# Re-laying the stacked Q and K operands of both attentions: 96 interleaved rows plus four shift rows, whole-tile stores per group, and strided K loads

A Trainium2 kernel in raw Bass, reviewed for correctness before it was run.

## The reference

~~~python
import numpy as np
import jax
import jax.numpy as jnp
def _softmax(x, axis=-1):
    return jax.nn.softmax(x, axis=axis)
def _gelu(x):
    return jax.nn.gelu(x, approximate=True)
def _silu(x):
    return jax.nn.silu(x)
def _sigmoid(x):
    return jax.nn.sigmoid(x)
def _layernorm(x, axis=-1, eps=1e-05):
    m = jnp.mean(x, axis=axis, keepdims=True)
    v = jnp.var(x, axis=axis, keepdims=True)
    return (x - m) / jnp.sqrt(v + eps)
def _scatter_add(tgt, idx, src, axis=0):
    return tgt.at[idx].add(src)
def _segment_sum(src, seg, n):
    return jax.ops.segment_sum(src, seg, n)
kernel_name = 'mk_decoder_preln_d1_seqx_r8_babda7'
def setup_inputs(seed: int=0):
    np.random.seed(seed)
    _w = jnp.asarray
    def _rec_inputs():
        import jax
        import jax.numpy as jnp
        _rk = jax.random.key(seed)
        x = -0.0002928 + 1 * jax.random.normal(jax.random.fold_in(_rk, 1), (16, 128, 128), jnp.float32)
        _lenS = 128 - jax.random.randint(jax.random.fold_in(_rk, 7), (16,), 0, max(1, 128 // 4) + 1, jnp.int32)
        _lenS2 = 128 - jax.random.randint(jax.random.fold_in(_rk, 8), (16,), 0, max(1, 128 // 4) + 1, jnp.int32)
        _ctx_1024P = jax.random.normal(jax.random.fold_in(_rk, 11), (16, 16, 128), jnp.float32)
        _ctx_1024c = jax.random.dirichlet(jax.random.fold_in(_rk, 511), 0.3 * jnp.ones((16,), jnp.float32), (16, 128))
        _ctx_1024t = jnp.einsum('bsk,bkd->bsd', _ctx_1024c, _ctx_1024P)
        _ctx_1024t = _ctx_1024t * jax.lax.rsqrt(jnp.mean(jnp.square(_ctx_1024t)) + 1e-12) * 0.953939
        ctx_1024 = -1.39393e-06 + 0.999914 * (_ctx_1024t + 0.3 * jax.random.normal(jax.random.fold_in(_rk, 611), (16, 128, 128), jnp.float32))
        return (x, ctx_1024)
    x, ctx_1024 = _rec_inputs()
    def _L0_attn_setup():
        import jax, jax.numpy as jnp
        import numpy as np
        NUM_HEADS = 16
        def _rope_tables(seq_len, head_dim, dtype):
            pos = jnp.arange(seq_len, dtype=jnp.float32)
            inv = jnp.power(10000.0, -2.0 * jnp.arange(head_dim // 2, dtype=jnp.float32) / head_dim)
            ang = pos[:, None] * inv[None, :]
            cos = jnp.repeat(jnp.cos(ang), 2, axis=-1).astype(dtype)
            sin = jnp.repeat(jnp.sin(ang), 2, axis=-1).astype(dtype)
            return (cos[None, None], sin[None, None])
        def _rotate_half_interleaved(x):
            x2 = jnp.stack([-x[..., 1::2], x[..., ::2]], axis=-1)
            return x2.reshape(x.shape)
        key = jax.random.key(seed)
        k0, k1, k2, k3 = jax.random.split(key, 4)
        B, N, C = (2, 256, 128)
        s = 1.0 / np.sqrt(C)
        return {'x': jax.random.normal(k0, (B, N, C), dtype=jnp.float32), 'Wq': jax.random.normal(k1, (C, C), dtype=jnp.float32) * s, 'Wk': jax.random.normal(k2, (C, C), dtype=jnp.float32) * s, 'Wv': jax.random.normal(k3, (C, C), dtype=jnp.float32) * s}
    _L0_attn_all = _L0_attn_setup()
    _L0_attn_in = {k: v for k, v in _L0_attn_all.items() if k in ('Wq', 'Wk', 'Wv')}
    del _L0_attn_all
    def _L0_xattn_setup():
        import jax, jax.numpy as jnp
        import numpy as np
        D_MODEL = 128
        NUM_HEADS = 16
        HEAD_DIM = D_MODEL // NUM_HEADS
        key = jax.random.key(seed)
        ks = jax.random.split(key, 11)
        B, S, D = (2, 256, D_MODEL)
        s = 1.0 / np.sqrt(D)
        inp = {'query': jax.random.normal(ks[0], (B, S, D), jnp.float32), 'key': jax.random.normal(ks[1], (B, S, D), jnp.float32), 'value': jax.random.normal(ks[2], (B, S, D), jnp.float32), 'Wq': jax.random.normal(ks[3], (D, D), jnp.float32) * s, 'bq': jnp.zeros((D,), jnp.float32), 'Wk': jax.random.normal(ks[4], (D, D), jnp.float32) * s, 'bk': jnp.zeros((D,), jnp.float32), 'Wv': jax.random.normal(ks[5], (D, D), jnp.float32) * s, 'bv': jnp.zeros((D,), jnp.float32), 'Wo': jax.random.normal(ks[6], (D, D), jnp.float32) * s, 'bo': jnp.zeros((D,), jnp.float32)}
        return inp
    _L0_xattn_all = _L0_xattn_setup()
    _L0_xattn_in = {k: v for k, v in _L0_xattn_all.items() if k in ('Wq', 'bq', 'Wk', 'bk', 'Wv', 'bv', 'Wo', 'bo')}
    del _L0_xattn_all
    def _L0_ffn_setup():
        import jax, jax.numpy as jnp
        import numpy as np
        K_TOP = 2
        key = jax.random.key(seed)
        k1, k2, k3 = jax.random.split(key, 3)
        B, S, H, E = (4, 256, 128, 8)
        hidden_states = jax.random.normal(k1, (B, S, H), dtype=jnp.float32)
        router_w = jax.random.normal(k2, (E, H), dtype=jnp.float32) * 0.02
        expert_weights = jax.random.normal(k3, (E, H, H), dtype=jnp.float32) * 0.02
        return {'hidden_states': hidden_states, 'router_w': router_w, 'expert_weights': expert_weights}
    _L0_ffn_all = _L0_ffn_setup()
    _L0_ffn_in = {k: v for k, v in _L0_ffn_all.items() if k in ('router_w', 'expert_weights')}
    del _L0_ffn_all
    return {'x': x, 'ctx_1024': ctx_1024, 'L0_attn_Wq': _L0_attn_in['Wq'], 'L0_attn_Wk': _L0_attn_in['Wk'], 'L0_attn_Wv': _L0_attn_in['Wv'], 'L0_xattn_Wq': _L0_xattn_in['Wq'], 'L0_xattn_bq': _L0_xattn_in['bq'], 'L0_xattn_Wk': _L0_xattn_in['Wk'], 'L0_xattn_bk': _L0_xattn_in['bk'], 'L0_xattn_Wv': _L0_xattn_in['Wv'], 'L0_xattn_bv': _L0_xattn_in['bv'], 'L0_xattn_Wo': _L0_xattn_in['Wo'], 'L0_xattn_bo': _L0_xattn_in['bo'], 'L0_ffn_router_w': _L0_ffn_in['router_w'], 'L0_ffn_expert_weights': _L0_ffn_in['expert_weights']}
def reference(x, ctx_1024, L0_attn_Wq, L0_attn_Wk, L0_attn_Wv, L0_xattn_Wq, L0_xattn_bq, L0_xattn_Wk, L0_xattn_bk, L0_xattn_Wv, L0_xattn_bv, L0_xattn_Wo, L0_xattn_bo, L0_ffn_router_w, L0_ffn_expert_weights):
    import jax
    import jax.numpy as jnp
    def _L0_attn_ref(x, Wq, Wk, Wv):
        import jax, jax.numpy as jnp
        import numpy as np
        NUM_HEADS = 16
        def _rope_tables(seq_len, head_dim, dtype):
            pos = jnp.arange(seq_len, dtype=jnp.float32)
            inv = jnp.power(10000.0, -2.0 * jnp.arange(head_dim // 2, dtype=jnp.float32) / head_dim)
            ang = pos[:, None] * inv[None, :]
            cos = jnp.repeat(jnp.cos(ang), 2, axis=-1).astype(dtype)
            sin = jnp.repeat(jnp.sin(ang), 2, axis=-1).astype(dtype)
            return (cos[None, None], sin[None, None])
        def _rotate_half_interleaved(x):
            x2 = jnp.stack([-x[..., 1::2], x[..., ::2]], axis=-1)
            return x2.reshape(x.shape)
        B, N, C = x.shape
        H = NUM_HEADS
        D = C // H
        scale = D ** (-0.5)
        def heads(y):
            return y.reshape(B, N, H, D).transpose(0, 2, 1, 3)
        q = heads(x @ Wq.T)
        k = heads(x @ Wk.T)
        v = heads(x @ Wv.T)
        cos, sin = _rope_tables(N, D, x.dtype)
        q = q * cos + _rotate_half_interleaved(q) * sin
        k = k * cos + _rotate_half_interleaved(k) * sin
        attn = jnp.einsum('bhnd,bhmd->bhnm', q, k) * scale
        attn = jax.nn.softmax(attn, axis=-1)
        out = jnp.einsum('bhnm,bhmd->bhnd', attn, v)
        return out.transpose(0, 2, 1, 3).reshape(B, N, C)
    def _L0_xattn_ref(query, key, value, Wq, bq, Wk, bk, Wv, bv, Wo, bo):
        import jax, jax.numpy as jnp
        import numpy as np
        D_MODEL = 128
        NUM_HEADS = 16
        HEAD_DIM = D_MODEL // NUM_HEADS
        B, S, D = query.shape
        H, Hd = (NUM_HEADS, HEAD_DIM)
        Q = (query @ Wq.T + bq).reshape(B, S, H, Hd).transpose(0, 2, 1, 3)
        K = (key @ Wk.T + bk).reshape(B, S, H, Hd).transpose(0, 2, 1, 3)
        V = (value @ Wv.T + bv).reshape(B, S, H, Hd).transpose(0, 2, 1, 3)
        scale = 1.0 / jnp.sqrt(jnp.asarray(Hd, Q.dtype))
        scores = jnp.einsum('bhqd,bhkd->bhqk', Q, K) * scale
        attn = jax.nn.softmax(scores, axis=-1)
        out = jnp.einsum('bhqk,bhkd->bhqd', attn, V)
        out = out.transpose(0, 2, 1, 3).reshape(B, S, D)
        return out @ Wo.T + bo
    def _L0_ffn_ref(hidden_states, router_w, expert_weights):
        import jax, jax.numpy as jnp
        import numpy as np
        K_TOP = 2
        B, S, H = hidden_states.shape
        x = hidden_states.reshape(-1, H)
        logits = x @ router_w.T
        probs = jax.nn.softmax(logits, axis=-1)
        topk_vals, topk_idx = jax.lax.top_k(probs, K_TOP)
        topk_w = topk_vals / (topk_vals.sum(-1, keepdims=True) + 1e-06)
        expert_out = jnp.einsum('nh,eho->eno', x, expert_weights)
        combined = jnp.take_along_axis(expert_out.transpose(1, 0, 2), topk_idx[:, :, None], axis=1)
        combined = combined.transpose(1, 0, 2)
        remap_bias = jnp.take_along_axis(probs, topk_idx, axis=1).T[:, :, None]
        weights = topk_w.T[:, :, None]
        out = ((combined + remap_bias) * weights).sum(axis=0)
        return out.reshape(B, S, H)
    x = x + _L0_attn_ref(_layernorm(x, axis=-1), L0_attn_Wq, L0_attn_Wk, L0_attn_Wv)
    x = x + _L0_xattn_ref(_layernorm(x, axis=-1), ctx_1024, ctx_1024, L0_xattn_Wq, L0_xattn_bq, L0_xattn_Wk, L0_xattn_bk, L0_xattn_Wv, L0_xattn_bv, L0_xattn_Wo, L0_xattn_bo)
    x = x + _L0_ffn_ref(_layernorm(x, axis=-1), L0_ffn_router_w, L0_ffn_expert_weights)
    return x
_drawn_inputs = setup_inputs
def setup_inputs(seed=0):
    import zlib
    import numpy as np
    out = dict(_drawn_inputs(seed))
    spreads = {'L0_xattn_bq': (0.0, 0.1),
     'L0_xattn_bk': (0.0, 0.1),
     'L0_xattn_bv': (0.0, 0.1),
     'L0_xattn_bo': (0.0, 0.1)}
    factors = {}
    for name, (base, spread) in spreads.items():
        noise = np.random.default_rng([zlib.crc32(name.encode()), seed]).standard_normal(out[name].shape)
        drawn = base * np.exp(spread * noise) if base else spread * noise
        out[name] = jnp.asarray(drawn.astype(out[name].dtype))
    for name, factor in factors.items():
        out[name] = (out[name] * factor).astype(out[name].dtype)
    return out
~~~

## The kernel before

This version passed the check below.

Parts that the change does not touch are left out, as marked.

~~~python
from contextlib import ExitStack
import numpy as np
import concourse.bass as bass
from concourse import mybir
from concourse.alu_op_type import AluOpType as ALU
ACT = mybir.ActivationFunctionType
AX = mybir.AxisListType
F32 = mybir.dt.float32
BF16 = mybir.dt.bfloat16
B, N, C = 16, 128, 128
H, D = 16, 8
E = 8
GB = 4
NG = B // GB
TW = GB * N
HALF = H // 2
TERMS = 6
SLOTS = 8
ROWS = TERMS * D
SHIFT_ROWS = slice(ROWS, ROWS + 4)
STORED = B * N // 2
SELF, CONTEXT, CROSS, FFN = "self", "context", "cross", "ffn"
Q, K, CONTEXT_K = range(3)
EPS = 1e-5
class Step:
    def __init__(self, i, c, per=4):
        self.i, self.c, self.per = i, c, per
    def __add__(self, k):
        return Step(self.i, self.c + k, self.per)
    def count(self, per=1, more=0):
        static = per * self.c + more
        return static if self.i is None else self.i * (per * self.per) + static
    def turn(self, per=1, more=0):
        static = per * (self.c // 4) + more
        return static if self.i is None else self.i * per + static
    def slot(self, n):
        return self.c % n
    def ring(self):
        group = self.c // 4
        return group % 2 if self.i is None else (self.i + group) % 2
def build(nc, x, ctx_in, wq1, wk1, wv1, wq2, bq2, wk2, bk2, wv2, bv2, wo2, bo2, router, experts,
          constants, out):
    with ExitStack() as stack:
        def sb(name, shape, dt=F32):
            return stack.enter_context(nc.sbuf_tensor(name, shape, dt))
        def sem(name):
            return stack.enter_context(nc.semaphore(name))
        ps01 = stack.enter_context(nc.psum_tensor("ps01", [128, 2, 512], F32))
        ps23 = stack.enter_context(nc.psum_tensor("ps23", [128, 2, 512], F32))
        ps4 = stack.enter_context(nc.psum_tensor("ps4", [128, 512], F32))
        ps5 = stack.enter_context(nc.psum_tensor("ps5", [128, 512], F32))
        ps6 = stack.enter_context(nc.psum_tensor("ps6", [128, 512], F32))
        ps7 = stack.enter_context(nc.psum_tensor("ps7", [128, 512], F32))
        constants_s = sb("constants_s", [128, 5, 128])
        ident_s, order_s, rotate_s, cos_s, sin_s = (constants_s[:, n, :] for n in range(5))
        ident_b = sb("ident_b", [128, 128], BF16)
        raw = sb("raw", [128, 7, 128])
        wt = sb("wt", [128, 9, 128])
        Q1, RQ1, K1, RK1, V1, Q2, K2, V2, O2 = range(9)
        bqk_raw, bqk = sb("bqk_raw", [128, 2]), sb("bqk", [128, 2])
        brow = sb("brow", [1, 2, 128])
        bvo = sb("bvo", [128, 2, 128])
        ones_row = sb("ones_row", [1, 128])
        router_raw, router_t = sb("router_raw", [E, 128]), sb("router_t", [128, E])
        experts_s = sb("experts_s", [128, E, 128])
        zero_rows = sb("zero_rows", [128, B * N], BF16)
        minus_ones = sb("minus_ones", [2, HALF * TW], BF16)
        falling = sb("falling", [128, E])
        minus_half = sb("minus_half", [128, B])
        zeros = sb("zeros", [128, HALF * D])
        hid = sb("hid", [128, B, C])
        context = sb("context", [128, B, C])
        stats = sb("stats", [128, B, 6])
        mean, rstd = sb("mean", [128, B]), sb("rstd", [128, B])
        ln_a, ln_b, ln_c, ln_d, ln_e, ln_f = (sb(f"ln_{n}", [128, B]) for n in "abcdef")
        xh = sb("xh", [128, GB, C])
        xg = sb("xg", [128, GB, C])
        xts = [sb(f"xt{q}", [128, TW]) for q in range(2)]
        xt = xts[0]
        rope_a = [sb(f"rope_a{o}", [128, TW]) for o in range(2)]
        rope_b = [sb(f"rope_b{o}", [128, TW]) for o in range(2)]
        full = [sb(f"full{o}", [128, TW]) for o in range(2)]
        rest = [sb(f"rest{o}", [128, TW]) for o in range(2)]
        part = [sb(f"part{o}", [128, 3, B * N], BF16) for o in (Q, K, CONTEXT_K)]
        vall = sb("vall", [128, B, C])
        qst = sb("qst", [128, 2, HALF, TW], BF16)
        kst = sb("kst", [128, 2, 2, HALF, TW], BF16)
        smax = [sb(f"smax{q}", [128, 2, HALF]) for q in range(2)]
        shift = [sb(f"shift{q}", [128, 2, 2, HALF], BF16) for q in range(2)]
        shift_t = [sb(f"shift_t{q}", [4 * HALF, N], BF16) for q in range(2)]
        probs = [sb(f"probs{q}", [128, 2, 2, 4, N]) for q in range(2)]
        vpad = [sb(f"vpad{q}", [128, HALF, 2, 32]) for q in range(2)]
        ot = [sb(f"ot{q}", [128, 2, N]) for q in range(2)]
        rsum = [sb(f"rsum{q}", [128, H]) for q in range(2)]
        att = [sb(f"att{q}", [128, H, D]) for q in range(2)]
        att_t = [sb(f"att_t{q}", [128, N]) for q in range(2)]
        xt_all = vall
        gate = sb("gate", [128, B, E])
        gbias = sb("gbias", [128, B])
        g_l, g_p, g_w, g_q, g_r = (sb(f"g_{n}", [128, B, E]) for n in "lpwqr")
        g_first = [sb(f"g_first{k}", [128, B, E]) for k in range(2)]
        g_s = sb("g_s", [128, 7, B])
        xe = [sb(f"xe{q}", [128, N]) for q in range(2)]
        term = [[sb(f"term{q}{h}", [128, C]) for h in range(2)] for q in range(2)]
        terms, sums = [sb(f"terms{q}", [128, C]) for q in range(2)], [sb(f"sums{q}", [128, C]) for q in range(2)]
        acc = [[sb(f"acc{q}{h}", [128, C]) for h in range(2)] for q in range(2)]
        scratch = [nc.dram_tensor(f"scratch{o}", [2, SLOTS, 64, B * N], BF16).ap() for o in (Q, K, CONTEXT_K)]
        const_in, self_weights_in, weights_in, x_first, x_in, ctx_in_done, experts_in = (
            sem(n) for n in ("const_in", "self_weights_in", "weights_in", "x_first", "x_in", "ctx_in_done", "experts_in"))
        pool_const, dve_const, kst_zero, w_ps, w_sb, fill_out = (
            sem(n) for n in ("pool_const", "dve_const", "kst_zero", "w_ps", "w_sb", "fill_out"))
        x_stats = sem("x_stats")
        ln_step = {k: sem(f"ln_step_{k}") for k in (SELF, CROSS, FFN)}
        rstd_done = {k: sem(f"rstd_done_{k}") for k in (SELF, CROSS, FFN)}
        PROJECT = ("xh_done",
                   "x_ps",
                   "x_sb",
                   "proj",
                   "q_read", "k_read",
                   "q_full", "k_full",
                   "part1", "rest", "part2", "part3",
                   "v_sb")
        BIASED = ("xh_done", "x_ps", "x_sb", "proj",
                  "full",
                  "part1", "rest", "part2", "part3",
                  "v_sb")
        ATTEND = ("s_ps", "max_done",
                  "shift_hi", "shift_done", "shift_ps", "shift_sb",
                  "r_ps", "exp_done",
                  "vpad_done", "pv",
                  "ot_sb", "ot_ps",
                  "rsum_done", "att_done",
                  "att_ps", "att_sb", "y_ps", "bias_done",
                  "hid_done", "stat_done")
        S = {(ph, n): sem(f"{ph}_{n}") for ph, names in ((SELF, PROJECT + ATTEND), (CONTEXT, BIASED[1:]), (CROSS, BIASED[:-1] + ATTEND))
             for n in names}
        parts_out = {(ph, r): sem(f"{ph}_parts_out{r}") for ph in (SELF, CONTEXT, CROSS) for r in range(2)}
        stack_in = {(ph, j): sem(f"{ph}_stack_in{j}") for ph in (SELF, CROSS) for j in range(2)}
        shift_in = {(ph, q): sem(f"{ph}_shift_in{q}") for ph in (SELF, CROSS) for q in range(4)}
        (f_xh, f_xps, f_xsb, f_logits, f_exp, f_link, f_gate,
         f_xe, f_y, f_acc, f_term, f_terms, f_sums, f_result, f_out) = (
            sem(f"ffn_{n}") for n in ("xh", "x_ps", "x_sb", "logits", "exp", "link", "gate",
                                      "xe", "y", "acc", "term", "terms", "sums", "result", "out"))
        def need(eng, s, value):
            if not (isinstance(value, int) and value <= 0):
                eng.wait_ge(s, value)
        def groups(eng, body):
            body(Step(None, 0, 1), True)
            with eng.Fori(1, NG - 1) as i:
# ... lines 150 to 159 left out
        def tiles(eng, expert):
# ... lines 161 to 165 left out
            for c in range(B - GB, B):
                expert(Step(None, c))
        def live(b):
            return b.i is not None or 0 <= b.c < B
        def of_group(t, g):
            return t[:, bass.ds(g.count(GB), GB)]
        def batches(ap):
            return ap.rearrange("p (b n) -> p b n", b=GB)
        def part_of(o, n, g):
            return part[o][:, n, bass.ds(g.count(TW), TW)]
        block = stack.enter_context(nc.Block())
        @block.sync
        def _(sp):
            sp.dma_start(constants_s[:, :, :], constants.rearrange("k r c -> r k c")).then_inc(const_in, 16)
            for n, w in enumerate((wq1, wk1, wv1, wq2, wk2, wv2, wo2)):
                sp.dma_start(raw[:, n, :], w).then_inc(self_weights_in if n < 3 else weights_in, 16)
            for n, v in enumerate((bq2, bk2)):
                sp.dma_start(bqk_raw[:, n:n + 1], v.rearrange("(c a) -> c a", a=1)).then_inc(weights_in, 16)
            for n, v in enumerate((bv2, bo2)):
                sp.dma_start(brow[:, n, :], v.rearrange("(a c) -> a c", a=1)).then_inc(weights_in, 16)
            sp.dma_start(router_raw[:, :], router).then_inc(weights_in, 16)
            sp.dma_start(context[:, :, :], ctx_in.rearrange("b n c -> n b c")).then_inc(ctx_in_done, 16)
            sp.dma_start(experts_s[:, :, :], experts.rearrange("e h o -> h e o")).then_inc(experts_in, 16)
            sp.wait_ge(pool_const, 1)
            for a in range(2):
                sp.dma_start(scratch[Q][a, TERMS:SLOTS].rearrange("t c n -> (t c) n"), zero_rows[:, :]).then_inc(fill_out, 16)
            sp.wait_ge(kst_zero, 3)
            for a in range(2):
                sp.dma_start(kst[ROWS + 2 * a:ROWS + 2 * a + 2, :, a, :, :].rearrange("r q p n -> r q (p n)"),
                             minus_ones[:, :].unsqueeze(1).broadcast_to([2, 2, HALF * TW])).then_inc(fill_out, 16)
            def store_parts(ph, r, o, a):
                tokens = slice(r * STORED, (r + 1) * STORED)
                if a == 0:
                    count = NG * r + NG - 1 + o if ph == SELF else (r + 1) * NG // 2
                    sp.wait_ge(S[ph, "part2"], count)
                    sp.wait_ge(S[ph, "part3"], count)
                for n, (first, count) in enumerate(((0, 3), (3, 2), (5, 1))):
                    src = part[Q][:, 0:count, tokens] if o == Q else part[o][:, n:n + 1, tokens].broadcast_to(
                        [128, count, STORED])
                    sp.dma_start(scratch[o][a, first:first + count, :, tokens].rearrange("t c n -> c t n"),
                                 src[64 * a:64 * a + 64]).then_inc(parts_out[ph, r], 16)
            def attend(ph):
                def load(b):
                    tokens, own = bass.ds(b.count(N), 2 * N), slice(N * b.slot(4), N * b.slot(4) + 2 * N)
                    signal = stack_in[ph, b.slot(4) // 2]
                    sp.dma_start(qst[:, b.ring(), :, own],
                                 scratch[Q].rearrange("a t (d p) n -> (a t d) p n", d=D)[:, :, tokens]).then_inc(signal, 16)
                    for a in range(2):
                        src = scratch[K if ph == SELF else CONTEXT_K][a, 0:TERMS].rearrange("t (d p) n -> (t d) p n", d=D)
                        sp.dma_start(kst[64 * a:64 * a + ROWS, b.ring(), a, :, own], src[:, :, tokens]).then_inc(signal, 16)
                stores = 4 * 3 if ph == SELF else 2 * 3
                sp.wait_ge(parts_out[ph, 0], 16 * stores)
                if ph == SELF:
                    sp.wait_ge(fill_out, 16 * 4)
                else:
                    for r in range(2):
                        sp.wait_ge(parts_out[CONTEXT, r], 16 * 2 * 3)
                load(Step(None, 0))
                load(Step(None, 2))
                def step(t):
                    b = t + 1
                    if live(b):
                        sp.wait_ge(S[ph, "shift_sb"], b.count(1, 1))
                        sp.dma_start(qst[SHIFT_ROWS, b.ring(), :, N * b.slot(4):N * b.slot(4) + N], shift_t[b.slot(2)][:, :]).then_inc(
                            shift_in[ph, b.slot(4)], 16)
                    if -1 <= t.c <= (2 if ph == SELF else 0):
                        store_parts(ph, 1, (t.c + 1) // 2, (t.c + 1) % 2)
                    if ph == SELF and t.c in (4, 6, 8, 10):
                        store_parts(CONTEXT, (t.c - 4) // 4, CONTEXT_K, (t.c - 4) // 2 % 2)
                    b = t + 5
                    if b.slot(2) == 0 and live(b):
                        if b.i is None and b.c == STORED // N:
                            sp.wait_ge(parts_out[ph, 1], 16 * stores)
                        need(sp, S[ph, "r_ps"], t.count(4, -4))
                        load(b)
                for c in range(-2, B):
                    step(Step(None, c))
            for ph in (SELF, CROSS):
                for o in (Q, K) if ph == SELF else (Q,):
                    for a in range(2):
                        store_parts(ph, 0, o, a)
                attend(ph)
            for g in range(NG):
                own = slice(GB * g, GB * (g + 1))
                sp.wait_ge(f_result, GB * (g + 1))
                sp.dma_start(out[own].rearrange("b n c -> n b c"), hid[:, own, :]).then_inc(f_out, 16)
            sp.wait_ge(f_out, 16 * NG)
        @block.tensor
        def _(pe):
            pe.wait_ge(const_in, 16)
            pe.wait_ge(self_weights_in, 16 * 3)
            for n, (src, order) in enumerate(((0, order_s), (0, rotate_s), (1, order_s), (1, rotate_s), (2, ident_s))):
                last = pe.matmul(ps01[:, n // 4, 128 * (n % 4):128 * (n % 4) + 128], raw[:, src, :], order, start=True, stop=True)
            last.then_inc(w_ps, 1)
            pe.wait_ge(w_sb, 1)
            def prepare_weights():
                pe.wait_ge(weights_in, 16 * 9)
                pe.wait_ge(dve_const, 2)
                for n, order in enumerate((order_s, order_s, ident_s, ident_s)):
                    pe.matmul(ps6[:, 128 * n:128 * n + 128], raw[:, 3 + n, :], order, start=True, stop=True)
                pe.matmul(ps7[:, 0:2], order_s, bqk_raw[:, :], start=True, stop=True)
# ... lines 267 to 269 left out
            def turn(ph, g):
# ... lines 271 to 278 left out
                last.then_inc(S[ph, "x_ps"], 1)
            def values(ps, xt, w_v, signal):
                for j in range(GB):
                    last = pe.matmul(ps[:, C * j:C * j + C], xt[:, N * j:N * j + N], wt[:, w_v, :], start=True, stop=True)
                last.then_inc(signal, 1)
            def project_self(g, more):
                if not more:
# ... lines 286 to 292 left out
                values(ps4, xt, V1, S[SELF, "proj"])
                turn(*((SELF, g + 1) if more else (CONTEXT, Step(None, 0, 1))))
            def project(ph, g):
                pe.wait_ge(S[ph, "x_sb"], g + 1)
                if ph == CONTEXT and g == 0:
                    pe.wait_ge(w_sb, 2)
                    pe.wait_ge(S[SELF, "k_read"], NG)
                    pe.wait_ge(S[SELF, "v_sb"], NG)
                need(pe, S[ph, "full"], g - 1)
                ps, weight = (ps01, Q2) if ph == CROSS else (ps23, K2)
                pe.matmul(ps[:, g % 2], wt[:, weight, :], xts[g % 2][:, :], start=True, stop=True).then_inc(S[ph, "proj"], 1)
                if ph == CONTEXT:
                    need(pe, S[CONTEXT, "v_sb"], g - 1)
                    values((ps4, ps6)[g % 2], xts[g % 2], V2, S[CONTEXT, "proj"])
            def attend(ph):
                for read in (((SELF, "q_read"), (CONTEXT, "full"), (CONTEXT, "v_sb")) if ph == SELF else
                             ((CROSS, "full"),)):
                    pe.wait_ge(S[read], NG)
                def scores(b, u, a):
                    q, own = b.ring(), slice(N * b.slot(4), N * b.slot(4) + N)
                    if u == 0 and a == 0:
                        if b.slot(2) == 0:
                            pe.wait_ge(stack_in[ph, b.slot(4) // 2], b.turn(48, 48))
                    need(pe, S[ph, "max_done"], b.count(4, 2 * u + a - 1))
                    for p in range(4 * u, 4 * u + 4):
                        last = pe.matmul(ps01[:, a, N * (p % 4):N * (p % 4) + N], qst[:, q, p, own], kst[:, q, a, p, own],
                                         start=True, stop=True)
                    last.then_inc(S[ph, "s_ps"], 1)
                def shifted(b, u, a):
                    q, own = b.ring(), slice(N * b.slot(4), N * b.slot(4) + N)
                    if u == 0 and a == 0:
                        pe.wait_ge(shift_in[ph, b.slot(4)], b.turn(16, 16))
                    need(pe, S[ph, "exp_done"], b.count(4, 2 * u + a - 1))
                    for p in range(4 * u, 4 * u + 4):
                        last = pe.matmul(ps23[:, a, N * (p % 4):N * (p % 4) + N], kst[:, q, a, p, own], qst[:, q, p, own],
                                         start=True, stop=True)
                    last.then_inc(S[ph, "r_ps"], 1)
                def weigh(b, r):
                    if r == 0:
                        pe.wait_ge(S[ph, "exp_done"], b.count(4, 4))
                        pe.wait_ge(S[ph, "vpad_done"], b.count(1, 1))
                        need(pe, S[ph, "ot_sb"], b.count(1))
                    for s in range(2):
                        for j in range(4):
                            p = 2 * j + s
                            last = pe.matmul(ps4[32 * j:32 * j + 32, N * r:N * r + N], vpad[b.slot(2)][:, 4 * r + j, s, :],
                                             probs[b.slot(2)][:, p // 4, r, p % 4, :], start=(s == 0), stop=(s == 1),
                                             tile_position=(0, 32 * j))
                    if r == 1:
                        last.then_inc(S[ph, "pv"], 1)
                def step(t):
                    if live(t + 2):
                        scores(t + 2, 0, 0)
                        scores(t + 2, 0, 1)
                    if live(t):
                        shifted(t, 0, 0)
                        shifted(t, 0, 1)
                    b = t + 1
                    if live(b):
                        pe.wait_ge(S[ph, "shift_done"], b.count(1, 1))
                        need(pe, S[ph, "shift_sb"], b.count(1))
# ... lines 354 to 439 left out
        def _(act):
# ... lines 441 to 443 left out
            nc.scalar.copy(wt[:, 0:4, :].rearrange("i n o -> i (n o)"), ps01[:, 0])
            nc.scalar.copy(wt[:, 4, :], ps01[:, 1, 0:128]).then_inc(w_sb, 1)
            def copy_weights():
                act.wait_ge(w_ps, 2)
# ... lines 448 to 457 left out
            def project_self(g, more):
# ... lines 459 to 469 left out
                for o in (Q, K):
                    act.wait_ge(S[SELF, "rest"], g.count(2, o + 1))
                    nc.scalar.copy(part_of(o, 1, g), rest[o][:, :]).then_inc(S[SELF, "part2"], 1)
            def project(ph, g):
                o = Q if ph == CROSS else CONTEXT_K
# ... lines 475 to 481 left out
                if g >= 1:
                    act.wait_ge(S[ph, "rest"], g)
                    nc.scalar.copy(part_of(o, 1, Step(None, g - 1, 1)), rest[(g - 1) % 2][:, :]).then_inc(S[ph, "part2"], 1)
            def attend(ph):
                def exponentials(b, u):
                    for a in range(2):
                        act.wait_ge(S[ph, "r_ps"], b.count(4, 2 * u + a + 1))
                        if u == 0:
                            need(act, S[ph, "pv"], b.count(1, -1))
                        nc.scalar.activation(probs[b.slot(2)][:, u, a, :, :].rearrange("m p n -> m (p n)"), ps23[:, a, :],
                                             ACT.Exp, scale=D ** -0.5).then_inc(S[ph, "exp_done"], 1)
                def step(t):
                    b = t + 1
                    if live(b):
                        act.wait_ge(S[ph, "shift_ps"], b.count(1, 1))
                        old = b + -2
                        if live(old):
                            act.wait_ge(shift_in[ph, old.slot(4)], old.turn(16, 16))
                        nc.scalar.copy(shift_t[b.slot(2)][:, :], ps5[0:4 * HALF, 0:N // 2].bitcast(BF16)).then_inc(
                            S[ph, "shift_sb"], 1)
                    if live(t):
# ... lines 503 to 521 left out
            def front(g):
                act.wait_ge(f_xps, g + 1)
                nc.scalar.copy(xt_all[:, GB * g:GB * (g + 1), :].rearrange("c b n -> c (b n)"),
                               (ps5[:, :], ps01[:, 0])[g % 2]).then_inc(f_xsb, 1)
            copy_inputs(SELF, Step(None, 0, 1))
            groups(act, project_self)
# ... lines 528 to 553 left out
        def _(dve):
            nc.vector.memset(ones_row[:, :], 1.0).then_inc(dve_const, 1)
            nc.vector.memset(kst[:, 0, :, :, :], 0.0).then_inc(kst_zero, 1)
            def take_stats(first, end):
                for b in range(first, end):
                    nc.vector.bn_stats(stats[:, b, :], hid[:, b, :]).then_inc(x_stats, 1)
            def layernorm(done, k, first, end):
                ln, own, before = ln_step[k], slice(first, end), 7 if first else 0
                dve.wait_ge(done, end)
                nc.vector.tensor_tensor(ln_a[:, own], stats[:, own, 1], stats[:, own, 4], ALU.add).then_inc(ln, 1)
                nc.vector.tensor_tensor(ln_b[:, own], stats[:, own, 1], stats[:, own, 4], ALU.subtract).then_inc(ln, 1)
                nc.vector.tensor_tensor(ln_c[:, own], stats[:, own, 2], stats[:, own, 5], ALU.add).then_inc(ln, 1)
                dve.wait_ge(ln, before + 3)
                nc.vector.tensor_scalar(mean[:, own], ln_a[:, own], 0.5, None, ALU.mult).then_inc(ln, 1)
                nc.vector.scalar_tensor_tensor(ln_d[:, own], ln_b[:, own], 0.25, ln_b[:, own], ALU.mult, ALU.mult).then_inc(ln, 1)
                dve.wait_ge(ln, before + 5)
                nc.vector.scalar_tensor_tensor(ln_e[:, own], ln_c[:, own], 1.0 / C, ln_d[:, own], ALU.mult, ALU.add).then_inc(ln, 1)
                dve.wait_ge(ln, before + 6)
                nc.vector.tensor_scalar(ln_f[:, own], ln_e[:, own], EPS, None, ALU.add).then_inc(ln, 1)
            def normalise(g, k, last_read, done):
                dve.wait_ge(rstd_done[k], g.count(1, 1))
                need(dve, last_read, g.count(1))
                for j in range(GB):
                    b = g.count(GB, j)
                    last = nc.vector.tensor_scalar(xh[:, j, :], hid[:, b, :], mean[:, bass.ds(b, 1)], rstd[:, bass.ds(b, 1)],
                                                   ALU.subtract, ALU.mult)
                last.then_inc(done, 1)
            def inputs(ph, g):
                normalise(g, ph, S[ph, "x_ps"], S[ph, "xh_done"])
            def project(ph, g):
# ... lines 584 to 592 left out
                if ph == CONTEXT:
                    dve.wait_ge(S[ph, "proj"], 2 * g + 2)
                    nc.vector.tensor_tensor(context[:, GB * g:GB * g + GB, :], batches((ps4, ps6)[g % 2][:, :]),
                                            bvo[:, 0:1, :].broadcast_to([128, GB, C]), ALU.add).then_inc(S[ph, "v_sb"], 1)
            def project_self(g, more):
                if more:
# ... lines 599 to 609 left out
            def attend(ph):
                def maxima(b, u):
                    if u == 0:
                        need(dve, S[ph, "shift_done"], b.count(1, -1))
                    for a in range(2):
                        dve.wait_ge(S[ph, "s_ps"], b.count(4, 2 * u + a + 1))
                        nc.vector.tensor_reduce(smax[b.slot(2)][:, a, 4 * u:4 * u + 4],
                                                ps01[:, a, :].rearrange("n (p m) -> n p m", p=4), AX.X,
                                                ALU.max).then_inc(S[ph, "max_done"], 1)
                def step(t):
                    if live(t + 2):
                        maxima(t + 2, 0)
# ... lines 622 to 669 left out
            nc.vector.tensor_copy(ident_b[:, :], ident_s).then_inc(dve_const, 1)
            nc.vector.memset(kst[:, 1, 0, :, :], 0.0).then_inc(kst_zero, 1)
            groups(dve, project_self)
            dve.wait_ge(S[SELF, "rest"], 2 * NG)
# ... lines 674 to 681 left out
            front(NG - 1)
            dve.wait_ge(pool_const, 3)
            def route():
                links = []
# ... lines 686 to 718 left out
            def expert(b):
                q, k = b.slot(2), b.count()
                dve.wait_ge(f_y, b.count(1, 1))
                if b.c == 0 and b.i is None:
                    dve.wait_ge(f_gate, 1)
                need(dve, f_result, b.count(1, -1))
                for e in range(3):
                    for h in range(2):
                        y = (ps23, ps01)[q][:, h, C * e:C * e + C]
                        w = gate[:, k, 3 * h + e:3 * h + e + 1]
                        total = acc[q][h]
                        if e:
                            dve.wait_ge(f_acc, b.count(6, 2 * e + h - 1))
                            ins = nc.vector.scalar_tensor_tensor(total[:, :], y, w, total[:, :], ALU.mult, ALU.add)
                        elif h == 0:
                            ins = nc.vector.scalar_tensor_tensor(total[:, :], y, w, hid[:, k, :], ALU.mult, ALU.add)
                        else:
                            ins = nc.vector.tensor_scalar(total[:, :], y, w, gbias[:, bass.ds(k, 1)], ALU.mult, ALU.add)
                        ins.then_inc(f_acc, 1)
            route()
            tiles(dve, expert)
        @block.gpsimd
        def _(pool):
            nc.gpsimd.memset(minus_half[:, :], -0.5)
            nc.gpsimd.memset(minus_ones[:, :], -1.0)
            nc.gpsimd.memset(zero_rows[:, :], 0.0).then_inc(pool_const, 1)
            pool.wait_ge(pool_const, 1)
            def root(k, *of):
                for g in of:
                    own = slice(GB * g, GB * (g + 1))
                    pool.wait_ge(ln_step[k], 14 if g >= (1 if k == SELF else NG - 1) else 7)
                    nc.gpsimd.tensor_tensor(rstd[:, own], ln_f[:, own], minus_half[:, own], ALU.pow).then_inc(rstd_done[k], 1)
            def project_self(g, more):
                for o in (Q, K):
                    pool.wait_ge(S[SELF, "part1"], g.count(2, o + 1))
                    need(pool, S[SELF, "part2"], g.count(2, o - 1))
                    need(pool, S[SELF, "part3"], g.count(2, o - 1))
                    nc.gpsimd.tensor_tensor(rest[o][:, :], full[o][:, :], part_of(o, 0, g), ALU.subtract).then_inc(
                        S[SELF, "rest"], 1)
                for o in (Q, K):
                    pool.wait_ge(S[SELF, "part2"], g.count(2, o + 1))
                    pool.wait_ge(S[SELF, "rest"], g.count(2, o + 1))
                    nc.gpsimd.tensor_tensor(part_of(o, 2, g), rest[o][:, :], part_of(o, 1, g), ALU.subtract).then_inc(
                        S[SELF, "part3"], 1)
            def project(ph, g):
                o = Q if ph == CROSS else CONTEXT_K
                if g < NG:
                    pool.wait_ge(S[ph, "part1"], g + 1)
                    need(pool, S[ph, "part2"], g - 1)
                    need(pool, S[ph, "part3"], g - 1)
                    nc.gpsimd.tensor_tensor(rest[g % 2][:, :], full[g % 2][:, :], part_of(o, 0, Step(None, g, 1)),
                                            ALU.subtract).then_inc(S[ph, "rest"], 1)
                if g >= 1:
                    last = Step(None, g - 1, 1)
                    pool.wait_ge(S[ph, "part2"], g)
                    nc.gpsimd.tensor_tensor(part_of(o, 2, last), rest[last.c % 2][:, :], part_of(o, 1, last),
                                            ALU.subtract).then_inc(S[ph, "part3"], 1)
            def attend(ph):
                pool.wait_ge(S[SELF if ph == SELF else CONTEXT, "v_sb"], NG)
                pool.wait_ge(S[ph, "xh_done"], NG)
                def step(t):
                    b = t
                    if live(b):
# ... lines 782 to 788 left out
                    if live(b):
# ... lines 790 to 794 left out
                        else:
                            nc.gpsimd.tensor_tensor(row, bvo[:, 1, :], row, ALU.add).then_inc(S[ph, "bias_done"], 1)
                    b = t + 2
                    if live(b):
# ... lines 799 to 811 left out
            def constants():
                nc.gpsimd.memset(kst[:, 1, 1, :, :], 0.0).then_inc(kst_zero, 1)
                nc.gpsimd.memset(zeros[:, :], 0.0)
                for q in range(2):
                    nc.gpsimd.memset(vpad[q][:, :, :, :], 0.0)
                for e in range(E):
                    last = nc.gpsimd.memset(falling[:, e:e + 1], float(E - e))
                last.then_inc(pool_const, 1)
                pool.wait_ge(pool_const, 2)
                for q in range(2):
                    for s in range(2):
                        last = nc.gpsimd.memset(vpad[q][:, :, s, 2 * D * s + D:2 * D * s + 2 * D], 1.0)
                last.then_inc(pool_const, 1)
                pool.wait_ge(pool_const, 3)
            root(SELF, *range(NG))
            constants()
# ... lines 828 to 838 left out
            def expert(b):
                (s0, s1), (t0, t1), q = acc[b.slot(2)], term[b.slot(2)], b.slot(2)
                pool.wait_ge(f_term, b.count(2, 2))
                need(pool, f_result, b.count(1, -1))
                nc.gpsimd.tensor_tensor(terms[q][:, :], t0[:, :], t1[:, :], ALU.add).then_inc(f_terms, 1)
                pool.wait_ge(f_acc, b.count(6, 6))
                nc.gpsimd.tensor_tensor(sums[q][:, :], s0[:, :], s1[:, :], ALU.add).then_inc(f_sums, 1)
                pool.wait_ge(f_terms, b.count(1, 1))
                pool.wait_ge(f_sums, b.count(1, 1))
                nc.gpsimd.tensor_tensor(hid[:, b.count(), :], terms[q][:, :], sums[q][:, :], ALU.add).then_inc(f_result, 1)
            tiles(pool, expert)
NAMES = ["x", "ctx_1024", "L0_attn_Wq", "L0_attn_Wk", "L0_attn_Wv", "L0_xattn_Wq", "L0_xattn_bq", "L0_xattn_Wk",
         "L0_xattn_bk", "L0_xattn_Wv", "L0_xattn_bv", "L0_xattn_Wo", "L0_xattn_bo", "L0_ffn_router_w",
         "L0_ffn_expert_weights"]
def shape_constants():
    ident = np.eye(C, dtype=np.float32)
    order, rotate = np.zeros((C, C), np.float32), np.zeros((C, C), np.float32)
    cosines, sines = np.zeros((C, N), np.float32), np.zeros((C, N), np.float32)
    inv = np.power(np.float32(10000.0), (np.float32(-2.0) * np.arange(D // 2, dtype=np.float32) / np.float32(D)), dtype=np.float32)
    angle = np.arange(N, dtype=np.float32)[:, None] * inv[None, :]
    for a in range(2):
        for d in range(D):
            for p in range(HALF):
                row = a * 64 + d * HALF + p
                channel = (a * HALF + p) * D + d
                order[channel, row] = 1.0
                if d % 2 == 0:
                    rotate[channel + 1, row] = -1.0
                else:
                    rotate[channel - 1, row] = 1.0
                cosines[row], sines[row] = np.cos(angle[:, d // 2]), np.sin(angle[:, d // 2])
    return {"constants": np.stack([ident, order, rotate, cosines, sines])}
def kernel(**inputs):
    import concourse.bacc as bacc
    from concourse.bass_utils import run_bass_kernel_spmd as run
    nc = bacc.Bacc("TRN2", target_bir_lowering=False, num_devices=1)
    arrays, args = {}, []
    for name, a in [(n, np.ascontiguousarray(inputs[n])) for n in NAMES] + list(shape_constants().items()):
        arrays[f"in_{name}"] = a
        args.append(nc.dram_tensor(f"in_{name}", a.shape, mybir.dt.from_np(a.dtype), kind="ExternalInput").ap())
    args.append(nc.dram_tensor("out", (B, N, C), F32, kind="ExternalOutput").ap())
    build(nc, *args)
    r = run(nc, [arrays], core_ids=[0])
    return r.results[0]["out"]
~~~

## The change

The rewrite interleaves the two head halves in the row order, so that one token group's parts go to DRAM as full 128-partition stores instead of two 64-partition ones. The stacked operands shrink from 128 rows to `DEPTH = ROWS + 4` = 100: 96 term rows and four shift rows. The zero padding in `scratch` and its fill DMAs go away. Stores are tracked per group, and the cross-attention K loads are issued before the cross Q parts are ready.

~~~diff
--- before.py
+++ after.py
@@ -14,12 +14,10 @@
 NG = B // GB
 TW = GB * N
 HALF = H // 2
 TERMS = 6
-SLOTS = 8
-ROWS = TERMS * D
-SHIFT_ROWS = slice(ROWS, ROWS + 4)
-STORED = B * N // 2
+ROWS = TERMS * 2 * D
+DEPTH = ROWS + 4
 SELF, CONTEXT, CROSS, FFN = "self", "context", "cross", "ffn"
 Q, K, CONTEXT_K = range(3)
 EPS = 1e-5
 class Step:
@@ -62,9 +60,8 @@
         bvo = sb("bvo", [128, 2, 128])
         ones_row = sb("ones_row", [1, 128])
         router_raw, router_t = sb("router_raw", [E, 128]), sb("router_t", [128, E])
         experts_s = sb("experts_s", [128, E, 128])
-        zero_rows = sb("zero_rows", [128, B * N], BF16)
         minus_ones = sb("minus_ones", [2, HALF * TW], BF16)
         falling = sb("falling", [128, E])
         minus_half = sb("minus_half", [128, B])
         zeros = sb("zeros", [128, HALF * D])
@@ -103,9 +100,9 @@
         xe = [sb(f"xe{q}", [128, N]) for q in range(2)]
         term = [[sb(f"term{q}{h}", [128, C]) for h in range(2)] for q in range(2)]
         terms, sums = [sb(f"terms{q}", [128, C]) for q in range(2)], [sb(f"sums{q}", [128, C]) for q in range(2)]
         acc = [[sb(f"acc{q}{h}", [128, C]) for h in range(2)] for q in range(2)]
-        scratch = [nc.dram_tensor(f"scratch{o}", [2, SLOTS, 64, B * N], BF16).ap() for o in (Q, K, CONTEXT_K)]
+        scratch = [nc.dram_tensor(f"scratch{o}", [TERMS, 128, B * N], BF16).ap() for o in (Q, K, CONTEXT_K)]
         const_in, self_weights_in, weights_in, x_first, x_in, ctx_in_done, experts_in = (
             sem(n) for n in ("const_in", "self_weights_in", "weights_in", "x_first", "x_in", "ctx_in_done", "experts_in"))
         pool_const, dve_const, kst_zero, w_ps, w_sb, fill_out = (
             sem(n) for n in ("pool_const", "dve_const", "kst_zero", "w_ps", "w_sb", "fill_out"))
@@ -133,9 +130,10 @@
                   "att_ps", "att_sb", "y_ps", "bias_done",
                   "hid_done", "stat_done")
         S = {(ph, n): sem(f"{ph}_{n}") for ph, names in ((SELF, PROJECT + ATTEND), (CONTEXT, BIASED[1:]), (CROSS, BIASED[:-1] + ATTEND))
              for n in names}
-        parts_out = {(ph, r): sem(f"{ph}_parts_out{r}") for ph in (SELF, CONTEXT, CROSS) for r in range(2)}
+        parts_out = {(ph, g): sem(f"{ph}_parts_out{g}")
+                     for ph in (SELF, CONTEXT, CROSS) for g in range(NG)}
         stack_in = {(ph, j): sem(f"{ph}_stack_in{j}") for ph in (SELF, CROSS) for j in range(2)}
         shift_in = {(ph, q): sem(f"{ph}_shift_in{q}") for ph in (SELF, CROSS) for q in range(4)}
         (f_xh, f_xps, f_xsb, f_logits, f_exp, f_link, f_gate,
          f_xe, f_y, f_acc, f_term, f_terms, f_sums, f_result, f_out) = (
@@ -186,65 +184,68 @@
             sp.dma_start(router_raw[:, :], router).then_inc(weights_in, 16)
             sp.dma_start(context[:, :, :], ctx_in.rearrange("b n c -> n b c")).then_inc(ctx_in_done, 16)
             sp.dma_start(experts_s[:, :, :], experts.rearrange("e h o -> h e o")).then_inc(experts_in, 16)
             sp.wait_ge(pool_const, 1)
-            for a in range(2):
-                sp.dma_start(scratch[Q][a, TERMS:SLOTS].rearrange("t c n -> (t c) n"), zero_rows[:, :]).then_inc(fill_out, 16)
             sp.wait_ge(kst_zero, 3)
             for a in range(2):
                 sp.dma_start(kst[ROWS + 2 * a:ROWS + 2 * a + 2, :, a, :, :].rearrange("r q p n -> r q (p n)"),
                              minus_ones[:, :].unsqueeze(1).broadcast_to([2, 2, HALF * TW])).then_inc(fill_out, 16)
-            def store_parts(ph, r, o, a):
-                tokens = slice(r * STORED, (r + 1) * STORED)
-                if a == 0:
-                    count = NG * r + NG - 1 + o if ph == SELF else (r + 1) * NG // 2
-                    sp.wait_ge(S[ph, "part2"], count)
-                    sp.wait_ge(S[ph, "part3"], count)
-                for n, (first, count) in enumerate(((0, 3), (3, 2), (5, 1))):
-                    src = part[Q][:, 0:count, tokens] if o == Q else part[o][:, n:n + 1, tokens].broadcast_to(
-                        [128, count, STORED])
-                    sp.dma_start(scratch[o][a, first:first + count, :, tokens].rearrange("t c n -> c t n"),
-                                 src[64 * a:64 * a + 64]).then_inc(parts_out[ph, r], 16)
+            def store_parts(ph, o, g, count=1):
+                tokens = slice(g * TW, (g + count) * TW)
+                done = 2 * g + 1 + o if ph == SELF else g + count
+                sp.wait_ge(S[ph, "part2"], done)
+                sp.wait_ge(S[ph, "part3"], done)
+                for n, (first, terms) in enumerate(((0, 3), (3, 2), (5, 1))):
+                    src = part[Q][:, 0:terms, tokens] if o == Q else part[o][:, n:n + 1, tokens].broadcast_to(
+                        [128, terms, count * TW])
+                    sp.dma_start(scratch[o][first:first + terms, :, tokens].rearrange("t c n -> c t n"), src).then_inc(
+                        parts_out[ph, g], 16)
+            def places(b):
+                return slice(b * N, (b + 2) * N), b // GB % 2, slice(b % GB * N, (b % GB + 2) * N)
+            def load_q(ph, b):
+                tokens, ring, own = places(b)
+                sp.dma_start(qst[0:ROWS, ring, :, own],
+                             scratch[Q].rearrange("t (r p) n -> (t r) p n", p=HALF)[:, :, tokens]).then_inc(
+                    stack_in[ph, b % GB // 2], 16)
+            def load_k(ph, b):
+                tokens, ring, own = places(b)
+                src = scratch[K if ph == SELF else CONTEXT_K].rearrange("t (d a p) n -> a (t d) p n", a=2, p=HALF)
+                for a in range(2):
+                    sp.dma_start(kst[a:ROWS:2, ring, a, :, own], src[a, :, :, tokens]).then_inc(stack_in[ph, b % GB // 2], 16)
             def attend(ph):
-                def load(b):
-                    tokens, own = bass.ds(b.count(N), 2 * N), slice(N * b.slot(4), N * b.slot(4) + 2 * N)
-                    signal = stack_in[ph, b.slot(4) // 2]
-                    sp.dma_start(qst[:, b.ring(), :, own],
-                                 scratch[Q].rearrange("a t (d p) n -> (a t d) p n", d=D)[:, :, tokens]).then_inc(signal, 16)
-                    for a in range(2):
-                        src = scratch[K if ph == SELF else CONTEXT_K][a, 0:TERMS].rearrange("t (d p) n -> (t d) p n", d=D)
-                        sp.dma_start(kst[64 * a:64 * a + ROWS, b.ring(), a, :, own], src[:, :, tokens]).then_inc(signal, 16)
-                stores = 4 * 3 if ph == SELF else 2 * 3
-                sp.wait_ge(parts_out[ph, 0], 16 * stores)
-                if ph == SELF:
-                    sp.wait_ge(fill_out, 16 * 4)
-                else:
-                    for r in range(2):
-                        sp.wait_ge(parts_out[CONTEXT, r], 16 * 2 * 3)
-                load(Step(None, 0))
-                load(Step(None, 2))
-                def step(t):
-                    b = t + 1
-                    if live(b):
-                        sp.wait_ge(S[ph, "shift_sb"], b.count(1, 1))
-                        sp.dma_start(qst[SHIFT_ROWS, b.ring(), :, N * b.slot(4):N * b.slot(4) + N], shift_t[b.slot(2)][:, :]).then_inc(
-                            shift_in[ph, b.slot(4)], 16)
-                    if -1 <= t.c <= (2 if ph == SELF else 0):
-                        store_parts(ph, 1, (t.c + 1) // 2, (t.c + 1) % 2)
-                    if ph == SELF and t.c in (4, 6, 8, 10):
-                        store_parts(CONTEXT, (t.c - 4) // 4, CONTEXT_K, (t.c - 4) // 2 % 2)
-                    b = t + 5
-                    if b.slot(2) == 0 and live(b):
-                        if b.i is None and b.c == STORED // N:
-                            sp.wait_ge(parts_out[ph, 1], 16 * stores)
-                        need(sp, S[ph, "r_ps"], t.count(4, -4))
-                        load(b)
-                for c in range(-2, B):
-                    step(Step(None, c))
+                for b in range(-1, B + 1):
+                    if 0 <= b < B:
+                        sp.wait_ge(S[ph, "shift_sb"], b + 1)
+                        sp.dma_start(qst[ROWS:DEPTH, b // GB % 2, :, N * (b % GB):N * (b % GB) + N], shift_t[b % 2][:, :]).then_inc(
+                            shift_in[ph, b % 4], 16)
+                    if ph == SELF and b in (5, 7):
+                        store_parts(CONTEXT, CONTEXT_K, b - 5, 2)
+                    ahead = b + 4
+                    if ahead >= GB and ahead % 2 == 0 and ahead < B:
+                        if ahead % GB == 0:
+                            sp.wait_ge(parts_out[ph, ahead // GB], 16 * (6 if ph == SELF else 3))
+                        need(sp, S[ph, "r_ps"], 4 * (b - 2))
+                        load_q(ph, ahead)
+                        load_k(ph, ahead)
             for ph in (SELF, CROSS):
-                for o in (Q, K) if ph == SELF else (Q,):
-                    for a in range(2):
-                        store_parts(ph, 0, o, a)
+                own = (Q, K) if ph == SELF else (Q,)
+                if ph == CROSS:
+                    for g in (0, 2):
+                        sp.wait_ge(parts_out[CONTEXT, g], 16 * 3)
+                    sp.wait_ge(S[SELF, "r_ps"], 4 * B)
+                    load_k(CROSS, 0)
+                    load_k(CROSS, 2)
+                for g in range(NG):
+                    for o in own:
+                        store_parts(ph, o, g)
+                    if g == 1:
+                        sp.wait_ge(parts_out[ph, 0], 16 * 3 * len(own))
+                        if ph == SELF:
+                            sp.wait_ge(fill_out, 16 * 2)
+                        for b in (0, 2):
+                            load_q(ph, b)
+                            if ph == SELF:
+                                load_k(ph, b)
                 attend(ph)
             for g in range(NG):
                 own = slice(GB * g, GB * (g + 1))
                 sp.wait_ge(f_result, GB * (g + 1))
@@ -314,18 +315,18 @@
                         if b.slot(2) == 0:
                             pe.wait_ge(stack_in[ph, b.slot(4) // 2], b.turn(48, 48))
                     need(pe, S[ph, "max_done"], b.count(4, 2 * u + a - 1))
                     for p in range(4 * u, 4 * u + 4):
-                        last = pe.matmul(ps01[:, a, N * (p % 4):N * (p % 4) + N], qst[:, q, p, own], kst[:, q, a, p, own],
+                        last = pe.matmul(ps01[:, a, N * (p % 4):N * (p % 4) + N], qst[0:DEPTH, q, p, own], kst[0:DEPTH, q, a, p, own],
                                          start=True, stop=True)
                     last.then_inc(S[ph, "s_ps"], 1)
                 def shifted(b, u, a):
                     q, own = b.ring(), slice(N * b.slot(4), N * b.slot(4) + N)
                     if u == 0 and a == 0:
                         pe.wait_ge(shift_in[ph, b.slot(4)], b.turn(16, 16))
                     need(pe, S[ph, "exp_done"], b.count(4, 2 * u + a - 1))
                     for p in range(4 * u, 4 * u + 4):
-                        last = pe.matmul(ps23[:, a, N * (p % 4):N * (p % 4) + N], kst[:, q, a, p, own], qst[:, q, p, own],
+                        last = pe.matmul(ps23[:, a, N * (p % 4):N * (p % 4) + N], kst[0:DEPTH, q, a, p, own], qst[0:DEPTH, q, p, own],
                                          start=True, stop=True)
                     last.then_inc(S[ph, "r_ps"], 1)
                 def weigh(b, r):
                     if r == 0:
@@ -739,10 +740,9 @@
             tiles(dve, expert)
         @block.gpsimd
         def _(pool):
             nc.gpsimd.memset(minus_half[:, :], -0.5)
-            nc.gpsimd.memset(minus_ones[:, :], -1.0)
-            nc.gpsimd.memset(zero_rows[:, :], 0.0).then_inc(pool_const, 1)
+            nc.gpsimd.memset(minus_ones[:, :], -1.0).then_inc(pool_const, 1)
             pool.wait_ge(pool_const, 1)
             def root(k, *of):
                 for g in of:
                     own = slice(GB * g, GB * (g + 1))
@@ -858,9 +858,9 @@
     angle = np.arange(N, dtype=np.float32)[:, None] * inv[None, :]
     for a in range(2):
         for d in range(D):
             for p in range(HALF):
-                row = a * 64 + d * HALF + p
+                row = (d * 2 + a) * HALF + p
                 channel = (a * HALF + p) * D + d
                 order[channel, row] = 1.0
                 if d % 2 == 0:
                     rotate[channel + 1, row] = -1.0
~~~

## The check

The check is the build for the chip, then a run in the instruction-level simulator with its race detector on. The run must end, and the outputs must be finite and agree with the reference within bounds. The ways it can end:

A. it passes
B. a data race: two accesses to the same memory (SBUF, PSUM or DRAM) that nothing orders, a PSUM bank conflict among them
C. a semaphore race: a wait that different increments can meet, or an increment or clear that is not ordered with a wait and can change what the wait sees
D. deadlock or hang: instructions wait on each other for ever, whether the build finds the cycle, the simulator stops, or the run times out
E. NaN or inf turns up in an output or on the way
F. wrong values: finite, but they differ from the reference by more than the check allows
G. a read of memory that was never written or still holds another tile's data, or an access out of bounds
H. the build refuses the kernel: no space, an operand or instruction that the hardware rules do not allow, or a check of the builder such as low-precision accumulation
I. the chip stops the program with an error

## The review, before the run

**Row layout.** The constants now use `row = (d * 2 + a) * HALF + p`.
- `load_q` views scratch as `"t (r p) n -> (t r) p n"`, so stacked row = 16t + 2d + a.
- `load_k` writes `kst[a:ROWS:2, ring, a, :, own]` from `"t (d a p) n -> a (t d) p n"`: 48 rows of the same parity on both sides.
- The t stride is 128·2048, which is 8 times the d stride of 16·2048, so `(t d)` merges.
- Rows of the other half stay zero from the three `kst` memsets. The -1 rows sit at 96+2a and 97+2a.
- The order, rotate, cosine and bias rows all come from the same formula.
- A partition step of 2 in dim 0 of a DMA is the one unusual access pattern. The partition is still taken from dim 0, so it should build.

**Store counts.** `done = 2 * g + 1 + o` matches two increments per group in SELF, and `g + count` fits CONTEXT and CROSS. `parts_out` reaches 96 for SELF, 48 for CROSS and 48 for CONTEXT 0 and 2; the waits agree. `fill_out` now gets 2·16 and is waited at 32. `pool_const` still reaches 1 before the fills.

**Load counts.** One `load_q` and two `load_k` DMAs give 48 per turn, as `b.turn(48, 48)` expects. The cross K loads issued early add to the same 48. The load for batch 4 follows `shift_sb` ≥ 1. That implies PE has already passed its wait of 48 for batch 0, so turns cannot mix.

**Reuse.**
- Loading batch 8 into ring 0 needs `r_ps` ≥ 4·(4-2) = 8, so batches 0 and 1 are finished.
- The CROSS loads and the overwrite of `scratch[Q]` follow `sp.wait_ge(S[SELF, "r_ps"], 4 * B)`.
- All SELF stores are waited before the load of batch 12, so rewriting `part[Q]` for CROSS is ordered.

**Deadlock.** SP now waits for all four projected groups before `attend`. PE also waits for all four (`q_read`, `full`) before its own `attend`, and the projections need nothing from SP's attention DMAs. The CONTEXT stores at b = 5 and 7 need parts whose projection precedes SELF attention. No cycle found.

**Semaphores and PE operands.** About 130 semaphores are in use, against the 256 on the core, of which some are reserved. A contraction of 100 rows starting at partition 0 is ordinary.

**Least trusted place: rows 96 to 99 of `qst` when `scores` runs.** `scores` multiplies `qst[0:DEPTH, q, p, own]` by `kst[0:DEPTH, q, a, p, own]`, so it reads those four rows. The order for a batch is:
1. stack load
2. `scores`
3. maxima
4. shift transpose
5. `shift_sb`
6. DMA into `qst[ROWS:DEPTH, ...]`
7. `shifted`

The shift rows are therefore written only after `scores` has read them.

Before the change, the load filled all 128 rows of `qst` from eight slots. Slots 6 and 7 came from `zero_rows`, so the shift rows were zero at `scores` and were zeroed again at every ring reuse. Now `load_q` writes only `qst[0:ROWS, ...]`, the zero slots are gone, and no shown line clears `qst`. The three `kst_zero` memsets all target `kst`.

For batch 0 of SELF, rows 96 to 99 of ring 0, columns 0 to 127, have never been written. The simulator holds NaN there. Zeros in `kst` do not mask it, because 0·NaN is NaN, and two of the four rows are multiplied by -1. Every score of the batch becomes NaN, then the maximum, the shift, the exponentials and `hid`.

All eight ring and slot positions are first read this way. From batch 8 on the rows hold an old shift. Softmax would cancel that if it were finite.

The remedy is to limit `scores` to `0:ROWS`, or to zero those rows before first use.

The fault is a read of never-written SBUF. The doubt is whether the tool reports the read itself or the NaN it yields.

Chances: A 5%, B 4%, C 2%, D 3%, E 33%, F 3%, G 45%, H 4%, I 1%.

Forecast: G

## The result

The version read memory that it had not written, or went out of bounds.

~~~text
RuntimeError: Attempt to read data for sbuf tensor qst (id: 49) accessed memory that's partially uninitialized
~~~

## The repair

A later version passed the same check. Against the failing version:

~~~diff
--- before.py
+++ after.py
@@ -310,19 +310,19 @@
                              ((CROSS, "full"),)):
                     pe.wait_ge(S[read], NG)
                 def scores(b, u, a):
                     q, own = b.ring(), slice(N * b.slot(4), N * b.slot(4) + N)
                     if u == 0 and a == 0:
                         if b.slot(2) == 0:
                             pe.wait_ge(stack_in[ph, b.slot(4) // 2], b.turn(48, 48))
                     need(pe, S[ph, "max_done"], b.count(4, 2 * u + a - 1))
                     for p in range(4 * u, 4 * u + 4):
-                        last = pe.matmul(ps01[:, a, N * (p % 4):N * (p % 4) + N], qst[0:DEPTH, q, p, own], kst[0:DEPTH, q, a, p, own],
+                        last = pe.matmul(ps01[:, a, N * (p % 4):N * (p % 4) + N], qst[0:ROWS, q, p, own], kst[0:ROWS, q, a, p, own],
                                          start=True, stop=True)
                     last.then_inc(S[ph, "s_ps"], 1)
                 def shifted(b, u, a):
                     q, own = b.ring(), slice(N * b.slot(4), N * b.slot(4) + N)
                     if u == 0 and a == 0:
                         pe.wait_ge(shift_in[ph, b.slot(4)], b.turn(16, 16))
                     need(pe, S[ph, "exp_done"], b.count(4, 2 * u + a - 1))
                     for p in range(4 * u, 4 * u + 4):
                         last = pe.matmul(ps23[:, a, N * (p % 4):N * (p % 4) + N], kst[0:DEPTH, q, a, p, own], qst[0:DEPTH, q, p, own],
~~~

## Why

The fault is that `scores` contracts over four rows of `qst` that are written only later in the same batch.

The failing line multiplies `qst[0:DEPTH, q, p, own]` by `kst[0:DEPTH, q, a, p, own]`. `ROWS = TERMS * 2 * D` is 96 and `DEPTH = ROWS + 4` is 100, so rows 96 to 99 are part of the operand. Two DMAs write `qst`:
- `load_q` writes `qst[0:ROWS, ring, :, own]`, which is rows 0 to 95.
- The shift DMA writes `qst[ROWS:DEPTH, ...]`, which is rows 96 to 99, after `sp.wait_ge(S[ph, "shift_sb"], b + 1)`.

For batch 0 of the self phase the order is as follows. The stack load fills rows 0 to 95 of ring 0, and `scores` passes its wait on `stack_in`. The maxima are taken from the result of `scores`. The shift is built from the maxima and copied to `shift_t`, which raises `shift_sb`. Only then does the shift DMA fill rows 96 to 99. At the first `scores`, 96 of the 100 rows of the operand are written and four are not. That agrees with the message that a read of `qst` touched memory that is "partially uninitialized".

The earlier version did not meet this. Its load filled all 128 rows of `qst[:, b.ring(), :, own]` from eight slots, and slots 6 and 7 of `scratch[Q]` held `zero_rows`. The shift rows therefore came in as zeros with every load. The change removed the zero slots and cut the load to `0:ROWS`, but let the score matmul keep the shift rows.

The repair alters one line: both operands of `scores` become `0:ROWS`. This is a cure. The unshifted scores need only the 96 term rows. `load_q` writes all 96 of `qst`, and `load_k` writes 48 of each half of `kst`, where the earlier memsets left the other 48 zero; all of this is done before the `stack_in` wait passes. It also removes a second effect. From batch 8 on, a ring position holds the shift of the batch eight earlier, and the failing version would have subtracted it inside `scores` through the -1 rows. The true maximum would then not have been the value subtracted in `shifted`.

`shifted` keeps `0:DEPTH`, rightly, because it waits on `shift_in` before it reads the four rows. The new row constants, the per-group stores, the stepped `kst[a:ROWS:2, ...]` loads and the early cross K loads have no part in the message. They, and the dropped fill of `scratch`, are unchanged in the version that passed.

The message names the tensor but not the instruction. That the reader is the first `scores` follows from the code order and from the one-line repair, not from the message. No run shows what values the failing version would have given past this point.

## On a chip

It could do harm: by the code, the first pass on a chip would subtract whatever bytes rows 96 to 99 hold from the scores. NaN or inf patterns would spoil the batch and a large value could cost precision or drive the exponentials to overflow or to zero, while a modest finite value would mostly cancel in the softmax. This rests on the code alone; nothing shown says what those bytes hold at that time, and it was not run on a chip.

## The review in hindsight

The review named the cause, the letter and the remedy that the repair used: "limit `scores` to `0:ROWS`". The deciding step was to list every writer of `qst` after the zero slots had gone, and to set the shift DMA against `scores` in the chain of one batch. It found that "The shift rows are therefore written only after `scores` has read them".

It left 33% on E, unsure whether the tool would report the read or the NaN that it yields. The tool stopped at the read, so the NaN chain that the review traced never appeared in the run.

One step was passed over lightly. For batch 8 and later the review says "Softmax would cancel that", which holds as algebra. The subtracted shift would then be the batch's maximum less an old shift, so the exponent would no longer be bounded by zero. Overflow from that was not weighed. It did not affect the result.

The other suspicions it closed, such as the store counts, the 48 per load turn and the absence of a cycle, stand in lines that the passing version kept.

## What to carry to other kernels

When padding or a zero fill is removed, list who read the padded rows and check, for each reader, that its slice shrinks with the writer's or that another write of those rows is ordered before the read. Where an operand has rows that are filled late, compare the slice of every instruction that reads it with what has been written by that point, not with the tensor's final extent. Two matmuls that share the same operands can need different depths: here `scores` needs `ROWS` and `shifted` needs `DEPTH`.
